# A change to a kernel

A Trainium2 kernel in raw Bass. Each change is traced through the code before it is run; then its result is given, and at the end why.

## The inputs

From the reference program:

~~~python
kernel_name = 'mk_conv_attn_hybrid_d4_conv_nchw512_r4_86b449'
~~~

The reference program's inputs, by name, type and shape:

~~~text
x: float32 [16, 128, 32, 32]
L0_conv_conv_w: float32 [128, 8, 3, 3]
L0_conv_bn1_gamma: float32 [128]
L0_conv_bn1_beta: float32 [128]
L0_conv_bn2_gamma: float32 [128]
L0_conv_bn2_beta: float32 [128]
L0_conv_prelu_a: float32 [128]
L1_conv_w_qkv: float32 [384, 128]
L1_conv_w_dw: float32 [384, 1, 5, 5]
L1_conv_w_pw: float32 [48, 8, 8]
L1_conv_w_proj: float32 [128, 256]
L1_conv_bn_gamma: float32 [128]
L1_conv_bn_beta: float32 [128]
L2_attn_wq_s: float32 [128, 128]
L2_attn_wk_s: float32 [128, 128]
L2_attn_wv_r: float32 [128, 32]
L2_attn_wq_r: float32 [128, 128]
L2_attn_wk_ret: float32 [16, 16]
L2_attn_w_out: float32 [128, 128]
L2_ffn_router_w: float32 [11, 128]
L2_ffn_W1: float32 [6, 128, 341]
L2_ffn_b1: float32 [6, 341]
L2_ffn_W2: float32 [6, 341, 128]
L2_ffn_b2: float32 [6, 128]
L3_attn_Wq: float32 [128, 4096]
L3_attn_bq: float32 [4096]
L3_attn_Wk: float32 [128, 1024]
L3_attn_bk: float32 [1024]
L3_attn_Wv: float32 [128, 1024]
L3_attn_bv: float32 [1024]
L3_attn_Wo: float32 [1024, 128]
L3_attn_bo: float32 [128]
L3_ffn_gate_w: float32 [1, 128, 8]
L3_ffn_experts: float32 [8, 128, 128]
~~~

## The kernel

This version passes the check below. Parts that the changes do not touch are left out, as marked.

~~~python
from contextlib import ExitStack
import concourse.bass as bass
from concourse import mybir
F32 = mybir.dt.float32
BF16 = mybir.dt.bfloat16
ALU = mybir.AluOpType
ACT = mybir.ActivationFunctionType
AX = mybir.AxisListType
C = 128
B = 16
HW = 32
N = HW * HW
T = B * N
CH = 512
NCH = T // CH
EPS = 1e-5
class Chain:
    def __init__(self, eng, sem, base=0):
        self.eng, self.sem, self.base, self.n = eng, sem, base, 0
    def __call__(self, ins):
        self.n += 1
        ins.then_inc(self.sem, 1)
        self.eng.wait_ge(self.sem, self.base + self.n)
# ... lines 24 to 33 left out
    def sb(self, name, shape, dt=F32):
        return self.ctx.enter_context(self.nc.sbuf_tensor(f"{self.tag}_{name}", shape, dt))
    def ps(self, name, shape, dt=F32):
        return self.ctx.enter_context(self.nc.psum_tensor(f"{self.tag}_{name}", shape, dt))
    def sem(self, name):
        self.sems.append(self.nc.alloc_semaphore(f"{self.tag}_{name}"))
        return self.sems[-1]
# ... lines 41 to 54 left out
        s = m.sem("step")
# ... lines 56 to 79 left out
        Y = m.sb("Y", [C, T])
# ... lines 81 to 96 left out
        vec = m.sem("vec")
        act = m.sem("act")
        pe_s = m.sem("pe")
# ... lines 100 to 306 left out
SIDE = 36
# ... lines 308 to 310 left out
NF = len(PLACES)
# ... lines 312 to 315 left out
MARGIN = 1
# ... lines 317 to 326 left out
        for t, (py, px) in enumerate(PATTERN):
# ... lines 328 to 336 left out
def wait_if(eng, sem, value):
    if not isinstance(value, int) or value > 0:
        eng.wait_ge(sem, value)
# ... lines 340 to 360 left out
def phase_linatt(nc, K, D, X):
    with Mem(nc, "la") as m:
# ... lines 363 to 396 left out
        pool, vec = m.sem("pool"), m.sem("vec")
        const_ready, pad_zero, wagg_ready = m.sem("const_ready"), m.sem("pad_zero"), m.sem("wagg_ready")
# ... lines 399 to 408 left out
        def window(u, p, dy, dx, rows=HW):
# ... lines 410 to 428 left out
        with nc.Block() as block:
# ... lines 430 to 609 left out
            def _(v):
# ... lines 611 to 613 left out
                step(v.tensor_tensor(wpq[:, :], pwt[:, 0, :, :].rearrange("p j c -> p (j c)"), K["mask8"][:, :], ALU.mult))
# ... lines 615 to 625 left out
                    step(v.tensor_copy(densel[:, s, 16 * s:16 * s + 16], K["mask8"][:, 0:C:HD]))
# ... lines 627 to 633 left out
                        v.tensor_tensor(num_w[w][:, :], vkp[step[1]][:, 0:C], K["mask8"][:, :], ALU.mult)
# ... lines 635 to 666 left out
                def batch(b, u, last):
                    first = isinstance(b, int) and b == 0
# ... lines 669 to 682 left out
            def _(a):
# ... lines 684 to 696 left out
                def chunk(b, c, last):
                    a.wait_ge(acc_ready, acc_aggregate(b, last) + c + 1)
                    part, h = c // 2, c % 2
# ... lines 700 to 746 left out
def phase_linatt_norm(nc, K, D, X):
    with Mem(nc, "lan") as m:
# ... lines 749 to 752 left out
        S, T0, V = (cv[:, i:i + 1] for i in range(3))
# ... lines 754 to 756 left out
        pool, vec = m.sem("pool"), m.sem("vec")
        W = 2 * N
        NT = T // W
# ... lines 760 to 801 left out
def over(eng, total, step, r=2, peel=1):
# ... lines 803 to 812 left out
    def __init__(self, m, K, X, r=2):
        self.K, self.X, self.r = K, X, r
# ... lines 815 to 882 left out
def phase_attn_prep(nc, K, D, X):
    R = 4
    with Mem(nc, "ap") as m:
# ... lines 886 to 891 left out
        part = [m.sb(f"part{w}", [C, 2, 3, CH], BF16) for w in range(R)]
# ... lines 893 to 896 left out
        pw = m.ps("pw", [C, C])
        w_in, pool, m_ready, w_ready, wu_mm = (m.sem(x) for x in ("w_in", "pool", "m_ready", "w_ready", "wu_mm"))
        vec = m.sem("vec")
        z_ready, uv_ready, high, left1, mid, low = (m.sem(x) for x in ("z_ready", "uv_ready", "high", "left1", "mid", "low"))
# ... lines 901 to 903 left out
        with nc.Block() as block:
# ... lines 905 to 930 left out
                def step(n, w, last):
                    ln.gpsimd(g, n, w % 2)
                    if not isinstance(n, int) or n > 1:
                        lows(n - 2, (w - 2) % R)
# ... lines 935 to 938 left out
            def _(pe):
# ... lines 940 to 943 left out
                def step(n, u, last):
                    ln.tensor_back(pe, n, u)
                    if ahead(n):
                        ln.tensor_front(pe, n + 2, u)
                    pe.wait_ge(ln.saved, n + 1)
                    for z, w in enumerate((wq, wk)):
                        wait_if(pe, left1, 2 * n - 1 + z)
                        pe.matmul(pz[z][:, :], w[:, :], xc[u][:, :], start=True, stop=True).then_inc(z_ready, 1)
                    for h in range(2):
                        wait_if(pe, uv_saved, 2 * n - 1 + h)
                        for r in range(2):
                            k = 2 * h + r
                            done = pe.matmul(puv[h][:, r, :], xc[u][:, k * C:(k + 1) * C], wuv[:, :], start=True, stop=True)
                        done.then_inc(uv_ready, 1)
# ... lines 958 to 969 left out
                def step(n, w, last):
                    u = w % 2
                    wait_if(v, uv_ready, 2 * n - 2)
                    ln.vector_save(v, n, xc[u][:, :])
                    if not isinstance(n, int) or n > 0:
                        results(n - 1, (w - 1) % R)
                    if ahead(n):
                        ln.vector_stats(v, n + 2, u)
# ... lines 978 to 993 left out
                def step(n, w, last):
                    if not isinstance(n, int) or n > 0:
                        mids(n - 1, (w - 1) % R)
                    if not last:
                        ln.scalar(a, n + 1, (w + 1) % 2)
                    if ahead(n, 3):
                        ln.sync(a, n + 3, (w + 1) % 2)
                    for z in range(2):
                        a.wait_ge(z_ready, 2 * n + z + 1)
                        wait_if(a, z_out[w], 16 // R * (n - w))
                        a.activation(part[w][:, z, 0, :], pz[z][:, :], ACT.Copy, scale=SCALE if z == 0 else 1.0).then_inc(high, 1)
# ... lines 1005 to 1050 left out
def phase_attn(nc, K, D, X):
# ... lines 1052 to 1056 left out
    with Mem(nc, "at") as m:
# ... lines 1058 to 1075 left out
        S = [m.ps(f"S{u}", [C, CH]) for u in range(RING)]
        num = m.ps("num", [C, CH])
        den = m.ps("den", [C, CH])
        w_in, const_ready = m.sem("w_in"), m.sem("const_ready")
# ... lines 1080 to 1097 left out
        def side_at(b, what, last=False):
# ... lines 1099 to 1110 left out
        def side_free(b, at):
# ... lines 1112 to 1115 left out
            before = SIDE0 if is_first(b) else SIDE3 if tail else SIDE1 if isinstance(b, int) and b == 1 else SIDE2
# ... lines 1117 to 1121 left out
        with nc.Block() as block:
            @block.sync
            def _(sp):
# ... lines 1125 to 1131 left out
                def rows(b, u, z):
# ... lines 1133 to 1147 left out
                def slot(b, u, last):
# ... lines 1149 to 1170 left out
            def _(g):
                for u in range(2):
                    g.memset(ko[u][KQ:KM, :, :], 1.0).then_inc(const_ready, 1)
                def pair(b, i):
# ... lines 1175 to 1178 left out
                def retrieve(b, h, part, tokens):
                    done = (0, 1, 4, 7, 7, 9, 10)[part]
# ... lines 1181 to 1215 left out
                def slot(b, u, last):
# ... lines 1217 to 1230 left out
            def _(pe):
                pe.wait_ge(w_in, 16)
                pe.wait_ge(const_ready, 2)
                def fill(w, b, u, free, bank):
# ... lines 1235 to 1294 left out
                def slot(b, u, last):
                    first = is_first(b)
                    at = 0
# ... lines 1298 to 1319 left out
            def _(v):
# ... lines 1321 to 1366 left out
                def slot(b, u, last):
                    first = is_first(b)
                    at = 0
# ... lines 1370 to 1383 left out
            def _(a):
# ... lines 1385 to 1409 left out
                def slot(b, u, last):
                    first = is_first(b)
# ... lines 1412 to 1429 left out
def phase_norm(nc, K, X, Y, tag, tokens=None):
    with Mem(nc, tag) as m:
        R = 4
# ... lines 1433 to 1443 left out
                def step(n, u, last):
                    if tokens is None:
                        ln.scalar(a, n, u)
                        return
                    wait_if(a, tok_out[u], 16 // R * (n - u))
                    ln.scalar(a, n, u)
                    a.wait_ge(ln.xt_ready, n + 1)
                    a.dma_start(tokens[bass.ds(n * CH, CH), :].rearrange("(r p) c -> p r c", p=C), ln.xt[u][:, :, :])\
                     .then_inc(tok_out[u], 16)
# ... lines 1453 to 1458 left out
                def step(n, u, last):
                    ln.tensor_back(pe, n, u)
                    if ahead(n, R):
                        ln.tensor_front(pe, n + R, u)
# ... lines 1463 to 1467 left out
                def step(n, u, last):
                    ln.vector_save(v, n, Y[:, bass.ds(n * CH, CH)])
                    if ahead(n, R):
                        ln.vector_stats(v, n + R, u)
# ... lines 1472 to 1484 left out
        for j, part in enumerate(parts):
            w[i, j] = part / 6
    return w
def phase_router(nc, K, D, Y, wcol, b2w):
    with Mem(nc, "rt") as m:
# ... lines 1490 to 1506 left out
        w_in, vec, pe_s, act, rev_ready = (m.sem(x) for x in ("w_in", "vec", "pe", "act", "rev_ready"))
        mean_ready, max_ready, wt_ready, w11_ready, ew_ready = (
            m.sem(x) for x in ("mean_ready", "max_ready", "wt_ready", "w11_ready", "ew_ready"))
        NM, SUM, V1, V2, R1, S = (cv[:, i:i + 1] for i in range(6))
        with nc.Block() as block:
# ... lines 1512 to 1516 left out
            def _(g):
                g.iota(rev[:, :], pattern=[[-1, NP11]], base=NP11, channel_multiplier=0,
                       allow_small_or_imprecise_dtypes=True).then_inc(rev_ready, 1)
            @block.tensor
            def _(pe):
                pe.wait_ge(w_in, 64)
                pe.wait_ge(mean_ready, 1)
                pe.matmul(pl[:, :], mean[:, :], rw[:, :], start=True, stop=True).then_inc(pe_s, 1)
                pe.wait_ge(w11_ready, 1)
                pe.transpose(pt[:, :], t1[:, :], K["ident"][0:B, 0:B]).then_inc(pe_s, 1)
# ... lines 1527 to 1529 left out
                pe.matmul(p6[:, :], pw6[:, :], wT[:, :], start=True, stop=True).then_inc(pe_s, 1)
                pe.wait_ge(ew_ready, 1)
                pe.matmul(pb[:, :], b2[:, :], ew[:, :], start=True, stop=True).then_inc(pe_s, 1)
            @block.scalar
            def _(a):
                a.wait_ge(max_ready, 1)
                a.activation(p[:, :], pl[:, :], ACT.Exp, bias=NM, accum_out=SUM).then_inc(act, 1)
            @block.vector
            def _(v):
# ... lines 1539 to 1544 left out
                v.wait_ge(pe_s, 1)
# ... lines 1546 to 1564 left out
                v.wait_ge(pe_s, 2)
                step(v.tensor_copy(wT[:, :], pt[:, :]))
                v.sem_inc(wt_ready, 1)
                v.wait_ge(pe_s, 3)
# ... lines 1569 to 1573 left out
                v.wait_ge(pe_s, 4)
                step(v.tensor_copy(b2w[:, :], pb[:, :]))
def phase_ffn(nc, K, D, X, Y, wcol, b2w):
    R = 4
    LEAD = 2
    with Mem(nc, "ff") as m:
# ... lines 1580 to 1589 left out
        with nc.Block() as block:
# ... lines 1591 to 1596 left out
            def _(pe):
# ... lines 1598 to 1603 left out
                def batch(b, u, last):
                    pe.wait_ge(w2_ready, b + 1)
                    for j in range(ITEMS):
# ... lines 1607 to 1614 left out
                        done = pe.matmul(po[half][:, :], w2s[u][:, f, :], hs[j % R][:, :],
# ... lines 1616 to 1630 left out
            def _(v):
                v.wait_ge(w_in, 48)
                def scale(b, u):
                    wait_if(v, h_used, ITEMS * (b - 1))
                    v.tensor_tensor(w2s[u][:, :, :], w2[:, :, :],
                                    wcol[:, :, bass.ds(b, 1)].to_broadcast([C, FT, C]), ALU.mult).then_inc(w2_ready, 1)
# ... lines 1637 to 1648 left out
def phase_gqa(nc, K, D, X, Y):
    GH = G8 * H4
    TL = N // C
    with Mem(nc, "gq") as m:
# ... lines 1653 to 1678 left out
        w_in, vec, prep_mm, xs_ready, ks_ready, prep_done = (m.sem(x) for x in ("w_in", "vec", "prep_mm", "xs_ready", "ks_ready", "prep_done"))
# ... lines 1680 to 1685 left out
        with nc.Block() as block:
            @block.sync
            def _(sp):
                for dst, src in ((wk, "Wk"), (wqT, "WqT"), (wvT, "WvT"), (wo, "Wo")):
                    sp.dma_start(dst[:, :, :], D[src]).then_inc(w_in, 16)
                for dst, src in ((bkT, "bkT"), (bvT, "bvT"), (bqT, "bqT"), (bo, "bo")):
                    sp.dma_start(dst[:, :], D[src]).then_inc(w_in, 16)
                def step(b, u, last):
                    wait_if(sp, s_mm, b - 1)
                    sp.dma_start(ys[u][:, :], Y[:, bass.ds(b * N, N)]).then_inc(y_in[u], 16)
                over(sp, B, step)
            @block.tensor
            def _(pe):
# ... lines 1699 to 1714 left out
                pe.matmul(pc[:, :], K["ones"][:, :], bk_[:, :, :].rearrange("p i b -> p (i b)"), start=True, stop=True).then_inc(prep_mm, 1)
# ... lines 1716 to 1723 left out
                def sums(b):
                    pe.wait_ge(w_ready, b + 1)
                    pe.matmul(pws[:, :, :], K["ones"][:, :], sc[:, :, :], start=True, stop=True).then_inc(ws_mm, 1)
# ... lines 1727 to 1729 left out
                def step(b, u, last):
                    if not isinstance(b, int) or b + 2 < B:
                        scores(b + 2, u)
                    pe.wait_ge(a_ready, b + 1)
                    for h in range(2):
                        wait_if(pe, x_ready, 2 * b - 1 + h)
                        pe.matmul(po[h][:, :], A[u][:, :], Y[:, bass.ds(b * N + h * CH, CH)], start=True, stop=True).then_inc(o_mm, 1)
                    if not last:
                        sums(b + 1)
# ... lines 1739 to 1745 left out
            def _(v):
# ... lines 1747 to 1773 left out
                def below_max(b, st):
# ... lines 1775 to 1779 left out
                    st(v.reduce_max(red[:, :], scv, AX.X))
                    v.tensor_tensor(scv, scv, red[:, :].rearrange("p (t o) -> p t o", o=1).to_broadcast([C, TL * H4, G8]),
                                    ALU.subtract).then_inc(sub_ready2, 1)
                def weights(b, st):
                    v.wait_ge(e_ready, b + 1)
                    st(v.reduce_sum(red[:, :], scv, AX.X))
                    st(v.reciprocal(red[:, :], red[:, :]))
                    v.tensor_tensor(scv, scv, red[:, :].rearrange("p (t o) -> p t o", o=1).to_broadcast([C, TL * H4, G8]),
                                    ALU.mult).then_inc(w_ready, 1)
                def mixing(b, u, st):
                    v.wait_ge(ws_mm, b + 1)
                    st(v.reduce_sum(wsum[:, :], pws[:, :, :].rearrange("p t (h g) -> p g (t h)", g=G8), AX.X))
                    st(v.tensor_tensor(mix[:, :, :], vo[:, :, :], wsum[:, :].rearrange("p (g o) -> p g o", o=1).to_broadcast([C, G8, C]), ALU.mult))
                    st(v.tensor_mul(bt[:, :], bvo[:, :], wsum[:, :]))
                    wait_if(v, o_mm, 2 * b - 2)
                    st(v.reduce_sum(A[u][:, :], mix[:, :, :].rearrange("p g n -> p n g"), AX.X))
                    st(v.reduce_sum(bias[u][:, :], bt[:, :], AX.X))
                    st(v.tensor_add(bias[u][:, :], bias[u][:, :], bo[:, :]))
                    v.sem_inc(a_ready, 1)
                st = Chain(v, dstep)
                below_max(0, st)
                weights(0, st)
                FIRST = st.n
                def step(b, u, last):
                    st = Chain(v, dstep, NW * b + FIRST)
                    if not last:
                        below_max(b + 1, st)
                    mixing(b, u, st)
                    if not last:
                        weights(b + 1, st)
                        assert st.n == NW
                    for h in range(2):
                        v.wait_ge(o_mm, 2 * b + h + 1)
                        xb = X[:, bass.ds(b * N + h * CH, CH)]
                        v.scalar_tensor_tensor(xb, po[h][:, :], bias[u][:, :], xb, ALU.add, ALU.add).then_inc(x_ready, 1)
                over(v, B, step)
E8 = 8
ITERS = 8
TOP = N // E8
NT = T // C
# ... lines 1820 to 1882 stand in the diff
                                 zeros[:, :, :]).then_inc(zero_out, 16)
                sp.wait_ge(zero_out, 16 * (NT // 16))
# ... lines 1885 to 1979 stand in the diff
                step(v.tensor_tensor(cg[:, :, :], tmp[:, :, :], bc_t(uu[:, :]), ALU.mult))
                step(v.tensor_tensor(tmp[:, :, :], bc_t(ss[:, :]), tmp[:, :, :], ALU.subtract))
                step(v.tensor_tensor(tmp[:, :, :], tmp[:, :, :], bc_t(uu[:, :]), ALU.mult))
                step(v.tensor_scalar(tmp[:, :, :], tmp[:, :, :], -1.0, 1.0, ALU.mult, ALU.add))
# ... lines 1984 to 2059 stand in the diff
        ew = m.sb("ew", [C, E8, C])
        got = m.sb("got", [C, E8, C])
        gotT = m.sb("gotT", [C, E8, C])
        give = m.sb("give", [C, E8, C])
        rows = [m.sb(f"rows{u}", [C, TI, C]) for u in range(4)]
        pt = [m.ps(f"pt{u}", [C, C]) for u in range(2)]
        po = [m.ps(f"po{u}", [C, C]) for u in range(2)]
        px = [[m.ps(f"px{u}{h}", [C, 4, C]) for h in range(2)] for u in range(2)]
        e_in, got_in = m.sem("e_in"), m.sem("got_in")
        t_ready, t_saved, o_mm, o_saved, added = (m.sem(x) for x in ("t_ready", "t_saved", "o_mm", "o_saved", "added"))
        rows_in = [m.sem(f"rows_in{u}") for u in range(4)]
        out = [m.sem("out0"), m.sem("out1")]
        x_mm, x_ready = m.sem("x_mm"), m.sem("x_ready")
        with nc.Block() as block:
            @block.gpsimd
            def _(g):
                for e in range(E8):
                    g.indirect_dma_start(got[:, e, :], None, D["tokens"], bass.IndirectOffsetOnAxis(ap=ids[:, e:e + 1], axis=0))\
                     .then_inc(got_in, 16)
                for e in range(E8):
                    g.wait_ge(o_saved, e + 1)
                    if e:
                        g.wait_ge(added, 16 * e)
                    g.indirect_dma_start(D["res"], bass.IndirectOffsetOnAxis(ap=places[:, e:e + 1], axis=0), give[:, e, :], None,
                                         compute_op=ALU.add).then_inc(added, 16)
            @block.sync
            def _(sp):
                sp.dma_start(ew[:, :, :], D["experts"]).then_inc(e_in, 16)
                sp.wait_ge(added, 16 * E8)
                def step(b, u, last):
                    wait_if(sp, x_mm, 2 * b - 6)
                    sp.dma_start(rows[u][:, :, :], D["res"].rearrange("(p t) c -> p t c", p=C)[:, bass.ds(b * TI, TI), :])\
                      .then_inc(rows_in[u], 16)
                over(sp, B, step, 4)
            @block.tensor
            def _(pe):
                for e in range(E8):
                    pe.wait_ge(got_in, 16 * E8)
                    wait_if(pe, t_saved, e - 1)
                    pe.transpose(pt[e % 2][:, :], got[:, e, :], K["ident"][:, :]).then_inc(t_ready, 1)
# ... lines 2100 to 2104 left out
                def step(b, u, last):
                    pe.wait_ge(rows_in[u], 4 * (b - u) + 16)
                    for h in range(2):
                        wait_if(pe, x_ready, 2 * b + h - 3)
                        for r in range(4):
                            done = pe.transpose(px[u % 2][h][:, r, :], rows[u][:, 4 * h + r, :], K["ident"][:, :])
                        done.then_inc(x_mm, 1)
                over(pe, B, step, 4)
            @block.vector
            def _(v):
# ... lines 2115 to 2117 left out
                for e in range(E8):
                    v.wait_ge(o_mm, e + 1)
                    v.tensor_scalar(give[:, e, :], po[e % 2][:, :], ws[:, e:e + 1], None, ALU.mult).then_inc(o_saved, 1)
                def step(b, u, last):
                    for h in range(2):
                        v.wait_ge(x_mm, 2 * b + h + 1)
                        xb = X[:, bass.ds(b * N + h * CH, CH)]
                        v.tensor_tensor(xb, xb, px[u][h][:, :, :].rearrange("p r c -> p (r c)"), ALU.add).then_inc(x_ready, 1)
                over(v, B, step)
            @block.scalar
            def _(a):
                def step(b, u, last):
                    a.wait_ge(x_ready, 2 * b + 2)
                    a.dma_start(D["out"][bass.ds(b, 1)].rearrange("o c n -> c (o n)"), X[:, bass.ds(b * N, N)]).then_inc(out[u], 16)
# ... lines 2132 to 2134 left out
def build(nc, D):
    with ExitStack() as ctx:
        def sb(name, shape, dt=F32):
            return ctx.enter_context(nc.sbuf_tensor(name, shape, dt))
        K = {"ident": sb("ident", [C, C]), "ones": sb("ones", [C, C]),
             "neghalf": sb("neghalf", [C, C]), "mask8": sb("mask8", [C, C]),
             "eps": sb("eps", [C, 4]), "negone": sb("negone", [C, 4]),
             "stats": sb("bnstats", [C, NCH, 6])}
        X = sb("X", [C, T])
# ... lines 2144 to 2154 left out
        with Mem(nc, "ffn") as m:
            Y = m.sb("Y", [C, T])
# ... lines 2157 to 2160 left out
        with Mem(nc, "gqa") as m:
            Y = m.sb("Y", [C, T])
            phase_norm(nc, K, X, Y, "n3")
            phase_gqa(nc, K, D, X, Y)
        with Mem(nc, "moe") as m:
            Y = m.sb("Y", [C, T])
            ids, places = (m.sb(x, [C, E8], mybir.dt.int32) for x in ("ids", "places"))
            ws = m.sb("ws", [C, E8])
# ... lines 2169 to 2216 left out
    arrays, D = {}, {}
    for name, a in data.items():
        arrays[f"in_{name}_dram"] = a
        D[name] = nc.dram_tensor(f"in_{name}_dram", a.shape, mybir.dt.from_np(a.dtype), kind="ExternalInput").ap()
# ... lines 2221 to 2224 left out
~~~

## The check

Each version is built for the chip and then run in the instruction-level simulator with its race detector on. The run must end, and the outputs must be finite and agree with the reference within bounds. A version can fail by a data race, a semaphore race, a deadlock, NaN or inf, wrong values, a read of memory that it has not written, or a refusal by the build. The simulator fills memory that was never written with NaN and refuses most reads of bytes that still belong to an earlier tile.

## Change 1, to the kernel above

~~~diff
--- before.py
+++ after.py
@@ -1820,63 +1820,78 @@
 CLIP = 1e-10
 def phase_route(nc, K, D, Y, ids, places, ws):
     with Mem(nc, "sk") as m:
-        gw = m.sb("gw", [C, 4, C])
+        gw = m.sb("gw", [C, 32])
         gT = [m.sb(f"gT{u}", [C, CH]) for u in range(2)]
         G = m.sb("G", [C, NT, E8])
+        GE = m.sb("GE", [C, E8, NT])
         tmp = m.sb("tmp", [C, NT, E8])
+        tmpE = m.sb("tmpE", [C, E8, NT])
         cg = m.sb("cg", [C, NT, E8])
-        mask = m.sb("mask", [C, NT, E8], BF16)
-        oneb = m.sb("oneb", [C, C], BF16)
-        lower = m.sb("lower", [C, C], BF16)
         uu = m.sb("uu", [C, NT])
         ss = m.sb("ss", [C, NT])
         vv = m.sb("vv", [C, E8])
         part = m.sb("part", [C, E8])
-        thr = m.sb("thr", [C, E8], mybir.dt.int32)
-        cand = m.sb("cand", [C, E8], mybir.dt.int32)
-        bit = m.sb("bit", [C, E8], mybir.dt.int32)
-        cnt = m.sb("cnt", [C, E8])
-        need = m.sb("need", [C, E8])
-        tot = m.sb("tot", [C, NT, E8])
-        cum = m.sb("cum", [C, E8, NT])
-        zero = m.sb("zero", [C, NT])
-        slot, token = m.sb("slot", [C, 1]), m.sb("token", [C, C])
-        before = m.sb("before", [C, E8, NT])
-        onehot = m.sb("onehot", [C, E8, NT])
-        upto = m.sb("upto", [C, E8, NT])
-        wE = m.sb("wE", [C, E8, NT])
-        onehotT = m.sb("onehotT", [C, E8, C])
-        rows = m.sb("rows", [C, E8, 2, C])
-        tile_of, base, rank, tok = (m.sb(x, [C, E8]) for x in ("tile_of", "base", "rank", "tok"))
-        sel = m.sb("sel", [C, E8, C])
         zeros = m.sb("zeros", [C, 16, C])
-        pcn = m.ps("pcn", [C, 16, E8])
-        pp = [m.ps(f"pp{h}", [C, 64, E8]) for h in range(2)]
-        pq = [m.ps(f"pq{h}", [C, 64, E8]) for h in range(2)]
-        pw = [m.ps(f"pw{h}", [C, 64, E8]) for h in range(2)]
-        pr = m.ps("pr", [C, E8])
+        cgK = m.sb("cgK", [C, E8, 16, E8])
+        cgL = m.sb("cgL", [C, N])
+        emask = m.sb("emask", [C, E8])
+        same_e = m.sb("same_e", [C, C])
+        earlier = m.sb("earlier", [C, C])
+        token_sum = m.sb("token_sum", [C, C], BF16)
+        chunk = m.sb("chunk", [C, C])
+        ext = m.sb("ext", [C, 2], BF16)
+        slot, slots = m.sb("slot", [C, 1]), m.sb("slots", [C, C])
+        place = m.sb("place", [C, N])
+        cand = m.sb("cand", [C, 1], mybir.dt.int32)
+        miss = m.sb("miss", [C, 1], mybir.dt.int32)
+        count = m.sb("count", [C, 1])
+        ties = m.sb("ties", [C, 1])
+        need, need_here, first, end = (m.sb(x, [C, 1]) for x in ("need", "need_here", "first", "end"))
+        junk, junk2 = m.sb("junk", [C, N], BF16), m.sb("junk2", [C, N], BF16)
+        chosen = m.sb("chosen", [C, N])
+        tie = m.sb("tie", [C, N])
+        rank = m.sb("rank", [C, N])
+        chosen_b, rank_b, code_b = (m.sb(x, [C, N], BF16) for x in ("chosen_b", "rank_b", "code_b"))
+        here = m.sb("here", [C, C])
+        onehot = m.sb("onehot", [C, E8, C], BF16)
+        where = m.sb("where", [C, E8, 2])
+        local, pos, code, wden = (m.sb(x, [C, E8]) for x in ("local", "pos", "code", "wden"))
+        low = m.sb("low", [C, E8], mybir.dt.int32)
+        high = m.sb("high", [C, E8], mybir.dt.int32)
+        fr = [m.ps(f"fr{u}", [C, 2, CH]) for u in range(2)]
+        fw = [m.ps(f"fw{u}", [C, 2, CH]) for u in range(2)]
+        pp = [fr[0][:, u, :] for u in range(2)]
+        pq = [fr[1][:, u, :] for u in range(2)]
+        pr = fw[0][:, 0, 0:E8]
+        cgT = fw[1]
+        pcn = fw[0][:, 1, :]
         g_in, const_ready, pool = m.sem("g_in"), m.sem("const_ready"), m.sem("pool")
         g_copied, g_tp = m.sem("g_copied"), m.sem("g_tp")
-        g_mm, g_saved, vec, pe_s, v_ready = (m.sem(x) for x in ("g_mm", "g_saved", "vec", "pe", "v_ready"))
+        g_mm, g_saved, vec = (m.sem(x) for x in ("g_mm", "g_saved", "vec"))
+        sum_mm, part_ready = m.sem("sum_mm"), m.sem("part_ready")
         zero_out = m.sem("zero_out")
+        masks_ready = m.sem("masks_ready")
+        cgK_ready, cgT_ready, cgL_ready = (m.sem(x) for x in ("cgK_ready", "cgT_ready", "cgL_ready"))
         bisect_mm, bisect_vec = m.sem("bisect_mm"), m.sem("bisect_vec")
+        ties_ready, first_ties, chosen_ready, chosen_copied, token_mm = (
+            m.sem(x) for x in ("ties_ready", "first_ties", "chosen_ready", "chosen_copied", "token_mm"))
+        rank_ready, rank_copied, first_slots, code_ready = (
+            m.sem(x) for x in ("rank_ready", "rank_copied", "first_slots", "code_ready"))
+        onehot_ready, where_mm, where_read, found_mm, found_read = (
+            m.sem(x) for x in ("onehot_ready", "where_mm", "where_read", "found_mm", "found_read"))
         def bc_e(v8):
             return v8.rearrange("p (o e) -> p o e", o=1).to_broadcast([C, NT, E8])
         def bc_t(v):
             return v.rearrange("p (t o) -> p t o", o=1).to_broadcast([C, NT, E8])
-        found = (*pp, *pq)
-        def flat(bank):
-            return bank[:, :, :].rearrange("p t e -> p (t e)")
-        def bc_n(v8):
-            return v8.rearrange("p (e o) -> p e o", o=1).to_broadcast([C, v8.shape[-1], C])
+        def flat(pair):
+            return pair[:, :, :].rearrange("p h n -> p (h n)")
         BITS = 30
         NG4 = NCH // 4
         with nc.Block() as block:
             @block.sync
             def _(sp):
                 sp.wait_ge(const_ready, 1)
-                for j in range(4):
-                    sp.dma_start(gw[:, j, 32 * j:32 * j + E8], D["gate_w"]).then_inc(g_in, 16)
+                sp.dma_start(gw[:, 0:E8], D["gate_w"]).then_inc(g_in, 16)
                 sp.wait_ge(const_ready, 2)
                 for k in range(NT // 16):
                     sp.dma_start(D["res"].rearrange("(p t) c -> p t c", p=C)[:, 16 * k:16 * k + 16, :],
@@ -1885,95 +1900,117 @@
             @block.gpsimd
             def _(g):
                 step = Chain(g, pool)
-                step(g.memset(gw[:, :, :], 0.0))
+                step(g.memset(gw[:, :], 0.0))
                 g.sem_inc(const_ready, 1)
-                step(g.memset(oneb[:, :], 1.0))
-                step(g.memset(lower[:, :], 1.0))
-                step(g.memset(zero[:, :], 0.0))
                 step(g.memset(zeros[:, :, :], 0.0))
                 step(g.iota(slot[:, :], pattern=[[0, 1]], base=0, channel_multiplier=1, allow_small_or_imprecise_dtypes=True))
-                step(g.iota(token[:, :], pattern=[[1, C]], base=0, channel_multiplier=0, allow_small_or_imprecise_dtypes=True))
-                step(g.affine_select(out=lower[:, :], in_=lower[:, :], pattern=[[1, C]], base=-1,
-                                     channel_multiplier=-1, compare_op=ALU.is_ge, fill=0.0))
+                step(g.iota(slots[:, :], pattern=[[1, C]], base=0, channel_multiplier=0, allow_small_or_imprecise_dtypes=True))
+                step(g.iota(chunk[:, :], pattern=[[1, 16], [0, E8]], base=0, channel_multiplier=0, allow_small_or_imprecise_dtypes=True))
+                step(g.iota(place[:, :], pattern=[[1, N]], base=0, channel_multiplier=0, allow_small_or_imprecise_dtypes=True))
                 g.sem_inc(const_ready, 1)
+                g.wait_ge(masks_ready, 1)
+                g.affine_select(out=earlier[:, :], in_=same_e[:, :], pattern=[[1, C]], base=-1,
+                                channel_multiplier=-1, compare_op=ALU.is_ge, fill=0.0).then_inc(masks_ready, 1)
             @block.tensor
             def _(pe):
-                pe.wait_ge(g_in, 64)
-                pe.wait_ge(const_ready, 2)
+                pe.wait_ge(g_in, 16)
                 def step(n, u, last):
                     wait_if(pe, g_copied, n - 1)
                     for j in range(4):
-                        done = pe.matmul(pp[u][:, :, :].rearrange("p t e -> p (t e)"), gw[:, j, :],
-                                         Y[:, bass.ds((4 * n + j) * CH, CH)], start=(j == 0), stop=(j == 3))
+                        done = pe.matmul(pp[u][32 * j:32 * j + 32, :], gw[:, :],
+                                         Y[:, bass.ds((4 * n + j) * CH, CH)], start=True, stop=True)
                     done.then_inc(g_mm, 1)
                     if not isinstance(n, int) or n:
                         tokens(n - 1, 1 - u)
                 def tokens(n, u):
                     pe.wait_ge(g_copied, n + 1)
-                    wait_if(pe, g_saved, n - 1)
+                    wait_if(pe, g_saved, 2 * n - 2)
                     for k in range(4):
-                        done = pe.transpose(pq[u][:, :, :].rearrange("p t e -> p (t e)")[:, k * C:(k + 1) * C],
+                        done = pe.transpose(pq[u][:, k * C:(k + 1) * C],
                                             gT[u][:, k * C:(k + 1) * C], K["ident"][:, :])
                     done.then_inc(g_tp, 1)
                 over(pe, NG4, step, 2, 2)
                 tokens(NG4 - 1, 1)
                 for i in range(ITERS):
-                    pe.wait_ge(v_ready, i + 1)
-                    pe.matmul(pr[:, :], K["ones"][:, :], part[:, :], start=True, stop=True).then_inc(pe_s, 1)
+                    pe.wait_ge(part_ready, i + 1)
+                    pe.matmul(pr, K["ones"][:, :], part[:, :], start=True, stop=True).then_inc(sum_mm, 1)
+                pe.wait_ge(cgK_ready, 1)
+                for k in range(E8):
+                    h, at = k // 4, slice((k % 4) * C, (k % 4 + 1) * C)
+                    done = pe.transpose(cgT[:, h, at], cgK[:, k, :, :].rearrange("p s e -> p (s e)"), K["ident"][:, :])
+                    if k % 4 == 3:
+                        done.then_inc(cgT_ready, 1)
+                pe.wait_ge(masks_ready, 2)
                 with pe.Fori(0, BITS + 1) as i:
                     pe.wait_ge(bisect_vec, i + 1)
-                    for c in range(8):
-                        last = pe.matmul(pcn[:, :, :], oneb[:, :], mask[:, 16 * c:16 * c + 16, :], start=(c == 0), stop=(c == 7))
-                    last.then_inc(bisect_mm, 1)
-                pe.wait_ge(v_ready, ITERS + 1)
+                    pe.matmul(pcn[:, 0:1], same_e[:, :], count[:, :], start=True, stop=True).then_inc(bisect_mm, 1)
+                pe.wait_ge(ties_ready, 1)
+                pe.matmul(fr[1][:, 0, 0:1], earlier[:, :], ties[:, :], start=True, stop=True).then_inc(first_ties, 1)
+                pe.wait_ge(chosen_copied, 1)
                 for h in range(2):
-                    pe.matmul(pp[h][:, :, :], lower[:, :], mask[:, 64 * h:64 * h + 64, :], start=True, stop=True)
-                    last = pe.matmul(pq[h][:, :, :], oneb[:, :], mask[:, 64 * h:64 * h + 64, :], start=True, stop=True)
-                last.then_inc(pe_s, 1)
-                pe.wait_ge(v_ready, ITERS + 2)
-                for h in range(2):
-                    pe.matmul(pp[h][:, :, :], lower[:, :], mask[:, 64 * h:64 * h + 64, :], start=True, stop=True)
-                    last = pe.matmul(pq[h][:, :, :], oneb[:, :], mask[:, 64 * h:64 * h + 64, :], start=True, stop=True)
-                last.then_inc(pe_s, 1)
-                pe.wait_ge(v_ready, ITERS + 3)
+                    done = pe.matmul(fr[0][:, h, :], token_sum[:, :], chosen_b[:, h * CH:(h + 1) * CH], start=True, stop=True)
+                done.then_inc(token_mm, 1)
+                pe.wait_ge(rank_ready, 1)
+                pe.matmul(fr[1][:, 1, 0:1], earlier[:, :], rank[:, N - 1:N], start=True, stop=True).then_inc(first_slots, 1)
+                pe.wait_ge(onehot_ready, 1)
                 for e in range(E8):
-                    h, at = e // 4, slice((e % 4) * C, (e % 4 + 1) * C)
-                    for bank, source in ((pp, onehot), (pq, upto), (pw, wE)):
-                        last = pe.transpose(flat(bank[h])[:, at], source[:, e, :], K["ident"][:, :])
-                last.then_inc(pe_s, 1)
-                pe.wait_ge(v_ready, ITERS + 4)
+                    done = pe.matmul(cgT[:, 0, 2 * e:2 * e + 2], onehot[:, e, :], ext[:, :], start=True, stop=True)
+                done.then_inc(where_mm, 1)
+                pe.wait_ge(rank_copied, 1)
+                pe.wait_ge(code_ready, 1)
                 for e in range(E8):
-                    last = pe.matmul(flat(found[e // 2])[:, (e % 2) * 2 * C:(e % 2 + 1) * 2 * C], onehotT[:, e, :],
-                                     rows[:, e, :, :], start=True, stop=True)
-                last.then_inc(pe_s, 1)
+                    if e == 1:
+                        pe.wait_ge(where_read, 1)
+                    if e >= 2:
+                        pe.wait_ge(found_read, e - 1)
+                    for bank, row in ((fr[e % 2], rank_b), (fw[e % 2], code_b)):
+                        for h in range(2):
+                            done = pe.matmul(bank[:, h, :], onehot[:, e, :], row[:, h * CH:(h + 1) * CH], start=True, stop=True)
+                    done.then_inc(found_mm, 1)
             @block.scalar
             def _(a):
                 def step(n, u, last):
                     a.wait_ge(g_mm, n + 1)
                     wait_if(a, g_tp, n - 1)
-                    a.copy(gT[u][:, :], pp[u][:, :, :].rearrange("p t e -> p (t e)")).then_inc(g_copied, 1)
+                    a.copy(gT[u][:, :], pp[u]).then_inc(g_copied, 1)
                 over(a, NG4, step)
+                a.wait_ge(cgT_ready, 2)
+                a.copy(cgL[:, CH:N], cgT[:, 1, :]).then_inc(cgL_ready, 1)
+                a.wait_ge(chosen_ready, 1)
+                a.copy(chosen_b[:, :], chosen[:, :]).then_inc(chosen_copied, 1)
+                a.wait_ge(rank_ready, 1)
+                a.copy(rank_b[:, :], rank[:, :]).then_inc(rank_copied, 1)
             @block.vector
             def _(v):
+                step = Chain(v, vec)
+                step(v.reduce_sum(emask[:, :], K["ident"][:, :].rearrange("p (s e) -> p e s", e=E8), AX.X))
+                v.tensor_copy(same_e[:, :].rearrange("p (s e) -> p s e", e=E8),
+                              emask[:, :].rearrange("p (o e) -> p o e", o=1).to_broadcast([C, 16, E8])).then_inc(masks_ready, 1)
+                step(v.tensor_copy(token_sum[:, :], K["mask8"][:, :]))
+                v.wait_ge(const_ready, 2)
+                step(v.tensor_tensor(chunk[:, :], chunk[:, :], K["mask8"][:, :], ALU.mult))
+                step(v.reduce_sum(first[:, :], chunk[:, :], AX.X))
+                step(v.tensor_scalar(ext[:, 0:1], first[:, :], 1.0 / E8, None, ALU.mult))
                 def save(n, u, last):
                     v.wait_ge(g_tp, n + 1)
+                    gates = pq[u].rearrange("p (k j x) -> p j k x", j=4, x=32)[:, :, :, 0:E8]
                     v.tensor_scalar(G[:, bass.ds(16 * n, 16), :].rearrange("p (j k) e -> p j k e", k=4),
-                                    pq[u][:, :, :].rearrange("p t e -> p (t e)")
-                                    .rearrange("p (k j x) -> p j k x", j=4, x=32)[:, :, :, 0:E8],
-                                    CLIP, None, ALU.max).then_inc(g_saved, 1)
+                                    gates, CLIP, None, ALU.max).then_inc(g_saved, 1)
+                    for_e = pq[u].rearrange("p (k j x) -> p x j k", j=4, x=32)[:, 0:E8, :, :]
+                    v.tensor_scalar(GE[:, :, bass.ds(16 * n, 16)].rearrange("p e (j k) -> p e j k", k=4),
+                                    for_e, CLIP, None, ALU.max).then_inc(g_saved, 1)
                 over(v, NG4, save)
-                v.wait_ge(g_saved, NG4)
-                step = Chain(v, vec)
-                gt = G[:, :, :].rearrange("p t e -> p e t")
+                v.wait_ge(g_saved, 2 * NG4)
                 for i in range(ITERS):
                     if i == 0:
-                        step(v.reduce_sum(part[:, :], gt, AX.X))
+                        step(v.reduce_sum(part[:, :], GE[:, :, :], AX.X))
                     else:
-                        step(v.tensor_tensor(tmp[:, :, :], G[:, :, :], bc_t(uu[:, :]), ALU.mult))
-                        step(v.reduce_sum(part[:, :], tmp[:, :, :].rearrange("p t e -> p e t"), AX.X))
-                    v.sem_inc(v_ready, 1)
-                    v.wait_ge(pe_s, i + 1)
-                    step(v.reciprocal(vv[:, :], pr[:, :]))
+                        step(v.tensor_tensor(tmpE[:, :, :], GE[:, :, :],
+                                             uu[:, :].rearrange("p (o t) -> p o t", o=1).to_broadcast([C, E8, NT]), ALU.mult))
+                        step(v.reduce_sum(part[:, :], tmpE[:, :, :], AX.X))
+                    v.sem_inc(part_ready, 1)
+                    v.wait_ge(sum_mm, i + 1)
+                    step(v.reciprocal(vv[:, :], pr))
                     step(v.tensor_tensor(tmp[:, :, :], G[:, :, :], bc_e(vv[:, :]), ALU.mult))
                     step(v.reduce_sum(ss[:, :], tmp[:, :, :], AX.X))
                     step(v.reciprocal(uu[:, :], ss[:, :]))
@@ -1984,76 +2021,67 @@
                 step(v.tensor_tensor(tmp[:, :, :], tmp[:, :, :], cg[:, :, :], ALU.subtract))
                 step(v.scalar_tensor_tensor(tmp[:, :, :].rearrange("p t e -> p (t e)"), cg[:, :, :].rearrange("p t e -> p (t e)"), 0.5,
                                             tmp[:, :, :].rearrange("p t e -> p (t e)"), ALU.is_gt, ALU.mult))
-                step(v.tensor_tensor(cg[:, :, :], cg[:, :, :], tmp[:, :, :], ALU.add))
-                step(v.memset(thr[:, :], 0))
+                v.tensor_tensor(cgK[:, :, :, :].rearrange("p k s e -> p s k e"), cg[:, :, :].rearrange("p (s k) e -> p s k e", k=E8),
+                                tmp[:, :, :].rearrange("p (s k) e -> p s k e", k=E8), ALU.add).then_inc(cgK_ready, 1)
+                step(v.memset(cand[:, :], 1 << (BITS - 1)))
+                v.wait_ge(cgT_ready, 1)
+                step(v.tensor_copy(cgL[:, 0:CH], cgT[:, 0, :]))
+                v.wait_ge(cgL_ready, 1)
                 for i in range(BITS):
-                    step(v.tensor_single_scalar(cand[:, :], thr[:, :], 1 << (BITS - 1 - i), ALU.bitwise_or))
-                    v.tensor_tensor(mask[:, :, :], cg[:, :, :], bc_e(cand[:, :].bitcast(F32)), ALU.is_ge).then_inc(bisect_vec, 1)
+                    bit = 1 << (BITS - 1 - i)
+                    v.tensor_scalar(junk[:, :], cgL[:, :], cand[:, :].bitcast(F32), None, ALU.is_ge, ALU.add,
+                                    accum_out=count[:, :]).then_inc(bisect_vec, 1)
                     v.wait_ge(bisect_mm, i + 1)
-                    step(v.reduce_sum(cnt[:, :], pcn[:, :, :].rearrange("p t e -> p e t"), AX.X))
-                    step(v.tensor_scalar(bit[:, :], cnt[:, :], float(TOP), float(1 << (BITS - 1 - i)), ALU.is_ge, ALU.mult))
-                    step(v.tensor_tensor(thr[:, :], thr[:, :], bit[:, :], ALU.bitwise_or))
-                thf = thr[:, :].bitcast(F32)
-                v.tensor_tensor(mask[:, :, :], cg[:, :, :], bc_e(thf), ALU.is_gt).then_inc(bisect_vec, 1)
+                    step(v.tensor_scalar(miss[:, :], pcn[:, 0:1], float(TOP), float(bit), ALU.is_lt, ALU.mult))
+                    step(v.tensor_tensor(cand[:, :], cand[:, :], miss[:, :], ALU.bitwise_xor))
+                    if bit > 1:
+                        step(v.tensor_single_scalar(cand[:, :], cand[:, :], bit >> 1, ALU.bitwise_or))
+                thr = cand[:, :].bitcast(F32)
+                v.tensor_scalar(chosen[:, :], cgL[:, :], thr, None, ALU.is_gt, ALU.add, accum_out=count[:, :]).then_inc(bisect_vec, 1)
+                v.tensor_scalar(tie[:, :], cgL[:, :], thr, None, ALU.is_equal, ALU.add, accum_out=ties[:, :]).then_inc(ties_ready, 1)
+                v.wait_ge(ties_ready, 1)
+                zero_row = zeros[:, :, :].rearrange("p t c -> p (t c)")[:, 0:N]
+                step(v.tensor_tensor_scan(rank[:, :], tie[:, :], zero_row, 0.0, ALU.add, ALU.add))
                 v.wait_ge(bisect_mm, BITS + 1)
-                step(v.reduce_sum(cnt[:, :], pcn[:, :, :].rearrange("p t e -> p e t"), AX.X))
-                step(v.tensor_scalar(need[:, :], cnt[:, :], -1.0, float(TOP), ALU.mult, ALU.add))
-                step(v.tensor_copy(G[:, :, :], mask[:, :, :]))
-                step(v.tensor_tensor(mask[:, :, :], cg[:, :, :], bc_e(thf), ALU.is_equal))
-                v.sem_inc(v_ready, 1)
-                v.wait_ge(pe_s, ITERS + 1)
-                for h in range(2):
-                    step(v.tensor_copy(tot[:, 64 * h:64 * h + 64, :], pq[h][:, :, :]))
+                step(v.tensor_scalar(need[:, :], pcn[:, 0:1], -1.0, float(TOP), ALU.mult, ALU.add))
+                v.wait_ge(first_ties, 1)
+                step(v.tensor_tensor(need_here[:, :], need[:, :], fr[1][:, 0, 0:1], ALU.subtract))
+                step(v.scalar_tensor_tensor(tie[:, :], rank[:, :], need_here[:, :], tie[:, :], ALU.is_le, ALU.mult))
+                v.tensor_tensor(chosen[:, :], chosen[:, :], tie[:, :], ALU.add).then_inc(chosen_ready, 1)
+                v.wait_ge(chosen_ready, 1)
+                v.tensor_tensor_scan(rank[:, :], chosen[:, :], zero_row, 0.0, ALU.add, ALU.add).then_inc(rank_ready, 1)
+                v.wait_ge(token_mm, 1)
+                v.scalar_tensor_tensor(code_b[:, :], cgL[:, :], 0.5, flat(fr[0]), ALU.is_gt, ALU.mult).then_inc(code_ready, 1)
+                v.wait_ge(rank_ready, 1)
+                v.wait_ge(first_slots, 1)
+                step(v.tensor_copy(first[:, :], fr[1][:, 1, 0:1]))
+                step(v.tensor_copy(ext[:, 1:2], first[:, :]))
+                step(v.tensor_tensor(end[:, :], first[:, :], rank[:, N - 1:N], ALU.add))
+                step(v.tensor_scalar(here[:, :], slots[:, :], first[:, :], None, ALU.is_ge))
+                step(v.scalar_tensor_tensor(here[:, :], slots[:, :], end[:, :], here[:, :], ALU.is_lt, ALU.mult))
+                v.tensor_tensor(onehot[:, :, :], here[:, :].rearrange("p (o n) -> p o n", o=1).to_broadcast([C, E8, C]),
+                                emask[:, :].rearrange("p (e o) -> p e o", o=1).to_broadcast([C, E8, C]), ALU.mult)\
+                 .then_inc(onehot_ready, 1)
+                v.wait_ge(where_mm, 1)
+                v.tensor_copy(where[:, :, :], cgT[:, 0, 0:2 * E8].rearrange("p (e z) -> p e z", z=2)).then_inc(where_read, 1)
+                v.wait_ge(where_read, 1)
+                step(v.tensor_scalar(local[:, :], where[:, :, 1], -1.0, slot[:, :], ALU.mult, ALU.add))
                 for e in range(E8):
-                    step(v.tensor_tensor_scan(cum[:, e, :], tot[:, :, e], zero[:, :], 0.0, ALU.add, ALU.add))
-                for h in range(2):
-                    step(v.tensor_tensor(tot[:, 64 * h:64 * h + 64, :], pp[h][:, :, :], tot[:, 64 * h:64 * h + 64, :], ALU.subtract))
-                step(v.tensor_tensor(tot[:, :, :], tot[:, :, :], cum[:, :, :].rearrange("p e t -> p t e"), ALU.add))
-                step(v.tensor_tensor(tot[:, :, :], tot[:, :, :], bc_e(need[:, :]), ALU.is_lt))
-                step(v.tensor_tensor(tot[:, :, :], tot[:, :, :], mask[:, :, :], ALU.mult))
-                step(v.tensor_tensor(G[:, :, :], G[:, :, :], tot[:, :, :], ALU.add))
-                step(v.reduce_sum(uu[:, :], G[:, :, :], AX.X))
-                step(v.tensor_scalar(uu[:, :], uu[:, :], 1.0, None, ALU.add))
-                step(v.reciprocal(uu[:, :], uu[:, :]))
-                step(v.scalar_tensor_tensor(tmp[:, :, :].rearrange("p t e -> p (t e)"), cg[:, :, :].rearrange("p t e -> p (t e)"), 0.5,
-                                            G[:, :, :].rearrange("p t e -> p (t e)"), ALU.is_gt, ALU.mult))
-                step(v.tensor_tensor(wE[:, :, :].rearrange("p e t -> p t e"), tmp[:, :, :], bc_t(uu[:, :]), ALU.mult))
-                step(v.tensor_copy(mask[:, :, :], G[:, :, :]))
-                v.sem_inc(v_ready, 1)
-                v.wait_ge(pe_s, ITERS + 2)
-                for h in range(2):
-                    tiles = slice(64 * h, 64 * h + 64)
-                    step(v.tensor_copy(tot[:, tiles, :], pq[h][:, :, :]))
-                    step(v.tensor_tensor(upto[:, :, tiles], pp[h][:, :, :].rearrange("p t e -> p e t"),
-                                         mask[:, tiles, :].rearrange("p t e -> p e t"), ALU.add))
-                for e in range(E8):
-                    step(v.tensor_tensor_scan(cum[:, e, :], tot[:, :, e], zero[:, :], 0.0, ALU.add, ALU.add))
-                step(v.tensor_scalar(before[:, :, :], cum[:, :, :], slot[:, :], None, ALU.is_le))
-                step(v.tensor_tensor(onehot[:, :, 1:NT], before[:, :, 0:NT - 1], before[:, :, 1:NT], ALU.subtract))
-                step(v.tensor_scalar(onehot[:, :, 0:1], before[:, :, 0:1], -1.0, 1.0, ALU.mult, ALU.add))
-                v.sem_inc(v_ready, 1)
-                step(v.reduce_sum(tile_of[:, :], before[:, :, :], AX.X))
-                step(v.tensor_tensor(before[:, :, :], before[:, :, :], tot[:, :, :].rearrange("p t e -> p e t"), ALU.mult))
-                step(v.reduce_sum(base[:, :], before[:, :, :], AX.X))
-                step(v.tensor_scalar(rank[:, :], base[:, :], -1.0, slot[:, :], ALU.mult, ALU.add))
-                v.wait_ge(pe_s, ITERS + 3)
-                for h in range(2):
-                    four = slice(4 * h, 4 * h + 4)
-                    for dst, bank in ((onehotT[:, four, :], pp), (rows[:, four, 0, :], pq), (rows[:, four, 1, :], pw)):
-                        step(v.tensor_copy(dst, flat(bank[h]).rearrange("p (k n) -> p k n", n=C)))
-                v.sem_inc(v_ready, 1)
-                v.wait_ge(pe_s, ITERS + 4)
-                pair = [flat(found[k]).rearrange("p (e z n) -> p e z n", z=2, n=C) for k in range(4)]
-                for k in range(4):
-                    step(v.tensor_tensor(sel[:, 2 * k:2 * k + 2, :], pair[k][:, :, 0, :], bc_n(rank[:, 2 * k:2 * k + 2]), ALU.is_le))
-                step(v.reduce_sum(tok[:, :], sel[:, :, :], AX.X))
-                step(v.scalar_tensor_tensor(ids[:, :], tile_of[:, :], float(C), tok[:, :], ALU.mult, ALU.add))
-                step(v.scalar_tensor_tensor(places[:, :], tok[:, :], float(NT), tile_of[:, :], ALU.mult, ALU.add))
-                step(v.tensor_tensor(sel[:, :, :], token[:, :].rearrange("p (o n) -> p o n", o=1).to_broadcast([C, E8, C]),
-                                     bc_n(tok[:, :]), ALU.is_equal))
-                for k in range(4):
-                    step(v.tensor_tensor(sel[:, 2 * k:2 * k + 2, :], sel[:, 2 * k:2 * k + 2, :], pair[k][:, :, 1, :], ALU.mult))
-                step(v.reduce_sum(ws[:, :], sel[:, :, :], AX.X))
+                    v.wait_ge(found_mm, e + 1)
+                    step(v.tensor_scalar(junk[:, :], flat(fr[e % 2]), local[:, e:e + 1], None, ALU.is_le, ALU.add,
+                                         accum_out=pos[:, e:e + 1]))
+                    if e:
+                        v.wait_ge(found_read, e)
+                    v.scalar_tensor_tensor(junk2[:, :], place[:, :], pos[:, e:e + 1], flat(fw[e % 2]), ALU.is_equal, ALU.mult,
+                                           accum_out=code[:, e:e + 1]).then_inc(found_read, 1)
+                step(v.scalar_tensor_tensor(ids[:, :], where[:, :, 0], float(N), pos[:, :], ALU.mult, ALU.add))
+                step(v.tensor_scalar(low[:, :], ids[:, :], C - 1, 7, ALU.bitwise_and, ALU.logical_shift_left))
+                step(v.tensor_single_scalar(high[:, :], ids[:, :], 7, ALU.logical_shift_right))
+                step(v.tensor_tensor(places[:, :], low[:, :], high[:, :], ALU.bitwise_or))
+                v.wait_ge(found_read, E8)
+                step(v.tensor_scalar(wden[:, :], code[:, :], 1.0, None, ALU.add))
+                step(v.reciprocal(wden[:, :], wden[:, :]))
+                step(v.scalar_tensor_tensor(ws[:, :], code[:, :], 0.5, wden[:, :], ALU.is_gt, ALU.mult))
 def phase_experts(nc, K, D, X, ids, places, ws):
     TI = N // C
     with Mem(nc, "ex") as m:
~~~

### Trace

1. The diff, hunk by hunk.
- Hunk 1: `gw` shrinks to [C,32]. New SBUF tiles include `GE`, `tmpE`, `cgK`, `cgL`, `same_e`, `earlier`, `ext` and `junk`. PSUM becomes `fr[0..1]` and `fw[0..1]`, two banks each and eight in all; `pp`, `pq`, `pr`, `cgT`, `pcn` are views of them. There are many new semaphores and one gate DMA.
- Hunk 2: new GpSimd iotas and `earlier`; column-tiled gate matmuls; a new TensorE tail; three ScalarE copies; a VectorE prologue and a second save into `GE`.
- Hunk 3: bisection on `cgL` with `accum_out`, tie handling, slot lookup, then `ids`, `places`, `ws`.

2. Banks: `pp[u]` is `fr[0]` bank u, `pq[u]` is `fr[1]` bank u, `pr` is `fw[0]` bank 0, `pcn` is `fw[0]` bank 1, and `cgT` is both banks of `fw[1]`. Every matmul writes at most 512 fp32 columns. SBUF: the removed tiles (`rows` 8 KiB; `tot`, `cum`, `before`, `upto`, `wE`, `onehotT`, `sel` 4 KiB each) roughly balance the added ones.

3. Gate matmuls: `gw` is zeroed, `const_ready` reaches 1, the DMA follows, and TensorE waits `g_in` 16. Outputs start at partitions 0, 32, 64, 96 with M=32. The Trainium skill, "TensorE: Matmul & The Clock Gate", lists these as the column tile positions and states that matmuls end in program order, so `done` covers all four. Each `start=True` clears only its own quadrant. The dropped `const_ready` 2 wait guarded `oneb` and `lower`, both removed.

4. Can the transposes into `pq[u]` meet the two saves? `tokens(n)` waits `g_saved` ≥ 2n−2: n=2 needs 2 (both saves of trip 0), n=7 needs 12 (trips 0 to 5). The slot's last user is trip n−2, so it is covered. `g_saved` 16 closes the loop before `GE` is read.

5. VectorE prologue: `emask` is stepped, and `same_e` raises `masks_ready` to 1. GpSimd waits 1, writes `earlier` and raises 2; TensorE waits 2. `chunk` is read after `const_ready` 2, which follows the chained iotas, so `slot`, `slots`, `place` and `zeros` are covered too. `token_sum` and `ext[:, 0:1]` reach TensorE through later VectorE increments after their `step` waits. `vec` counts from 0, since `save` does not use it.

6. `cgK` reads `cg` and `tmp` after stepped writes. Transposes k=0..3 fill `cgT` bank 0 (`cgT_ready` 1) and k=4..7 bank 1 (2). VectorE reads bank 0 while TensorE writes bank 1, and ScalarE reads bank 1 after 2: different banks. After the transpose, partition is s·8+e and column is k·128+p. With t=8s+k the token is 1024s+column, which matches `ids = where0*N + pos`. `places` = (id&127)<<7 | id>>7 equals the old `tok*NT + tile_of`.

7. Bisection, trip i: the count raises `bisect_vec` to i+1, the matmul raises `bisect_mm`, and VectorE reads `pcn` stepped before the next count. `junk`, `count` and `cand` are rewritten only after `bisect_mm` i+1, which follows completion of the previous count. `cand` starts at 2^29; the xor clears the bit on a miss and the or sets the next, which is the old search. Trip 31 follows the `is_gt` count.

8. Do the lone matmuls collide with VectorE reads? `fr[1][:,0,0:1]` is written after `ties_ready`, while VectorE reads `pcn` in `fw[0]`. `fr[0]` is written after `chosen_copied`; its earlier ScalarE reads ended at `g_copied` 8. `fr[1][:,1,0:1]` is written while VectorE reads `flat(fr[0])`, in other banks. The read of `fr[1]` bank 0 is stepped before `chosen_ready`.

9. Same-engine neighbours. `chosen` is written without `step`, but `bisect_mm` 31 implies its completion before the add. The first scan waits `ties_ready`. The second scan overwrites `rank` after the stepped `is_le` read and waits `chosen_ready`. `rank[:, N-1:N]` is read after `rank_ready`. ScalarE only reads `chosen` and `rank`, and neither is written again.

10. Final loop. Trip e=0 writes `fr[0]` and `fw[0]` after `code_ready`, which ends the read of `fr[0]`; `pr` and `pcn` reads were stepped long before. Trip e=1 writes `fw[1]` (`cgT`) after `where_read`, and `fr[1]` bank 1 was read stepped before `onehot_ready`. Trip e=2 waits `found_read` 1, and e=7 waits 6, the reader of e=5. The `fr` read is stepped before the `found_read` instruction. `junk2` is guarded by `found_read` ≥ e, and `code` by `found_read` 8. The `where` matmuls overwrite `cgT` bank 0 after its stepped copy.

11. Is bf16 exact? A partition holds at most 128 chosen tokens of its expert, so `rank_b`, `first` (≤128), chunk (≤15) and code (≤8) are integers below 256.

12. Are the masks consistent? `emask[p,e]` is 1 where p%8=e, and `same_e[p, s·8+e]` equals it. `earlier` keeps column−p−1 ≥ 0, so it sums earlier chunks of the same expert, in token order as before. `token_sum` needs blocks of 8 neighbouring partitions. The definition of `mask8` is left out. The printed line `densel[:, s, 16*s:16*s+16]` ← `mask8[:, 0:C:HD]` needs 16 columns, so HD=8, which fits an 8-wide block mask. With it, the `chunk` row sums to 8·s and 1/8 gives s.

13. Slot lookup: `here[p,n]` is 1 for first ≤ n < end, so `onehot[:, e, :]` selects one partition per slot. `local` = n − first. The count of inclusive ranks ≤ `local` is the position of chosen token number local+1. `code` is the number of experts choosing the token when cg > 0.5, and `ws` = 1/(code+1) or 0, matching the old `wE`. The denominator is at least 1.

14. Are the operands legal?
- Each instruction has at most one PSUM tensor input.
- `GE[:, :, bass.ds(16n,16)]` rearranged has three free dimensions, with the loop offset on the last.
- `tensor_scalar(..., None, ALU.is_ge, ALU.add, accum_out=...)` uses the second op as the reduction. The Trainium skill, "VectorE: DVE Perf Modes", describes such an op as a main instruction plus an accumulator read. It does not say which form the builder accepts, or whether a bf16 main output (`junk`, `junk2`) beside an fp32 accumulator trips a precision check.
- `tensor_scalar(low, ids, 127, 7, and, shift)` works int32 to int32.
- fp32 matmuls with one output column are new in `phase_route`; the Trainium skill does not say they are refused.

15. Weighing. The printed lines show no unordered access, no wait without its increments and no index mismatch. The riskiest new access is the e=1 write into `fw[1]`, which aliases `cgT`; `pe.wait_ge(where_read, 1)` closes it. The open risks, in order, are a build refusal of the `accum_out` forms or column-tiled fp32 matmuls, then wrong values if `mask8` differs from the 8-block form. The forecast is a pass.

Verdict before the run: it passes the check (chance of passing: 66 in 100).

### Result

The version passed the check. It also gave the right result on a Trainium2 chip.

## Why change 1 passed

A near version failed with a data race:

~~~text
PsumBankConflict: PSUM bank conflict (core 0): DVE READ(sk_fw0) and the earlier PE WRITE(sk_fw0) both use PSUM bank 5, partitions 0-31, and nothing orders them: the earlier instruction is PE instruction #14720 and engine DVE is only synchronized with PE instructions through #14719.
Prior Instruction I-23922 :  PE Matmult wait:S[sk_ties_ready]>=1 out=[dt.float32@sk_fw0_set+513:[[1024, 128], [1, 1]]] in=[dt.float32@sk_ties_set:[[1, 128], [1, 1]], dt.float32@sk_earlier_set:[[128, 128], [1, 128]]] start_tensor_calc=True stop_tensor_calc=True tile_size=(128, 128) tile_position=(0, 0)  update:S[sk_first_ties]++1
[cut]
~~~

From that version to this one (the hunks that bear on the fault; 4 others are left out):

~~~diff
--- before.py
+++ after.py
@@ -1946,5 +1946,5 @@
                     pe.matmul(pcn[:, 0:1], same_e[:, :], count[:, :], start=True, stop=True).then_inc(bisect_mm, 1)
                 pe.wait_ge(ties_ready, 1)
-                pe.matmul(pcn[:, 1:2], earlier[:, :], ties[:, :], start=True, stop=True).then_inc(first_ties, 1)
+                pe.matmul(fr[1][:, 0, 0:1], earlier[:, :], ties[:, :], start=True, stop=True).then_inc(first_ties, 1)
                 pe.wait_ge(chosen_copied, 1)
                 for h in range(2):
@@ -2046,5 +2046,5 @@
                 step(v.tensor_scalar(need[:, :], pcn[:, 0:1], -1.0, float(TOP), ALU.mult, ALU.add))
                 v.wait_ge(first_ties, 1)
-                step(v.tensor_tensor(need_here[:, :], need[:, :], pcn[:, 1:2], ALU.subtract))
+                step(v.tensor_tensor(need_here[:, :], need[:, :], fr[1][:, 0, 0:1], ALU.subtract))
                 step(v.scalar_tensor_tensor(tie[:, :], rank[:, :], need_here[:, :], tie[:, :], ALU.is_le, ALU.mult))
                 v.tensor_tensor(chosen[:, :], chosen[:, :], tie[:, :], ALU.add).then_inc(chosen_ready, 1)
~~~

The tightest place is the end of the bisection. After the last count matmul, TensorE and VectorE both run on. TensorE waits only `ties_ready` before its `earlier`·`ties` matmul. VectorE's last wait on TensorE is `bisect_mm` 31 before reading `pcn[:, 0:1]` for `need`. Nothing orders these two, so they must use different banks.

The rule is in the Trainium skill, "PSUM — Partial Sum Buffer": two engines on one bank and quadrant collide even at disjoint columns, with error status 1004 and wrong reads. The message applies the same rule.

The near version wrote `pcn[:, 1:2]`. The message shows it as I-23922, waiting on `sk_ties_ready`, with output `sk_fw0_set+513`: column 512+1, the second bank of `fw[0]`, bank 5. VectorE was synchronized only through #14719, and this matmul is #14720. The message is cut before the reader's line; in the printed code the `need` line is the only VectorE read of that bank after `ties_ready` is raised and before `v.wait_ge(first_ties, 1)`. The near version on a chip: not run.

The passing line is `pe.matmul(fr[1][:, 0, 0:1], earlier[:, :], ties[:, :], ...)`. That bank is `pq[0]`, whose last reads ended at `v.wait_ge(g_saved, 2 * NG4)`, before `ties_ready`. Its new reader, the `need_here` line, stands behind `v.wait_ge(first_ties, 1)`. The `need` read is the same in both versions. Here TensorE next writes the `pcn` bank in the final loop at e=0, after `code_ready`, which follows the stepped `need`.

The trace in hindsight. The forecast was right, and step 8 decided it: the ties matmul writes `fr[1]` while VectorE reads `pcn` in `fw[0]`. Step 15 named the e=1 write into `fw[1]` as riskiest; the near version broke at step 8's place instead.

Step 7's "Trip 31 follows the `is_gt` count" is false in its own numbering: `Fori(0, BITS + 1)` ends at i=30, which waits `bisect_vec` 31.

Steps 12 and 13 rested on the left-out `mask8`, inferred as 8-wide blocks. The build and the right result on the chip settle that doubt for these inputs. They also settle the open doubts on the `accum_out` forms, the column-tiled matmuls and the one-column fp32 matmuls.

To carry over. When a small matmul result is given a spare column of a PSUM tile in raw Bass, list every VectorE or ScalarE access to that whole bank that can run between the matmul's wait and its increment. A different column of the same bank and quadrant does not separate them; a semaphore or another bank does.
